# DLRM tower: seven one-hot tables instead of eight, three one-hot buffers, turn copies split by block between ScalarE and VectorE, a finer TensorE interleave, and a last bounce shared by two DMA queues

A Trainium2 kernel in raw Bass, reviewed for correctness before it was run.

## The reference

~~~python
import numpy as np
import jax
import jax.numpy as jnp
def _softmax(x, axis=-1):
    return jax.nn.softmax(x, axis=axis)
def _gelu(x):
    return jax.nn.gelu(x, approximate=True)
def _silu(x):
    return jax.nn.silu(x)
def _sigmoid(x):
    return jax.nn.sigmoid(x)
def _layernorm(x, axis=-1, eps=1e-05):
    m = jnp.mean(x, axis=axis, keepdims=True)
    v = jnp.var(x, axis=axis, keepdims=True)
    return (x - m) / jnp.sqrt(v + eps)
def _scatter_add(tgt, idx, src, axis=0):
    return tgt.at[idx].add(src)
def _segment_sum(src, seg, n):
    return jax.ops.segment_sum(src, seg, n)
kernel_name = 'mk_dlrm_tower_d1_rec_r8_f4760c'
def setup_inputs(seed: int=0):
    np.random.seed(seed)
    _w = jnp.asarray
    def _rec_inputs():
        import jax
        import jax.numpy as jnp
        _tk = jax.random.key(seed)
        ids = jnp.stack([jax.random.randint(jax.random.fold_in(_tk, 200 + f), (2048,), 0, v, jnp.int32) for f, v in enumerate([125000, 1000, 12500, 1250, 1000, 1250, 1250, 1250, 12500, 12500, 1250, 1000, 1250, 12500, 1250, 1000, 1250, 1000, 12500, 1250, 12500, 12500, 1000, 1250, 1250, 1250])], axis=1)
        tbl_0 = 0.05 * jax.random.normal(jax.random.fold_in(_tk, 500 + 0), (125000, 128), jnp.float32)
        tbl_1 = 0.05 * jax.random.normal(jax.random.fold_in(_tk, 500 + 1), (1000, 128), jnp.float32)
        tbl_2 = 0.05 * jax.random.normal(jax.random.fold_in(_tk, 500 + 2), (12500, 128), jnp.float32)
        tbl_3 = 0.05 * jax.random.normal(jax.random.fold_in(_tk, 500 + 3), (1250, 128), jnp.float32)
        tbl_4 = 0.05 * jax.random.normal(jax.random.fold_in(_tk, 500 + 4), (1000, 128), jnp.float32)
        tbl_5 = 0.05 * jax.random.normal(jax.random.fold_in(_tk, 500 + 5), (1250, 128), jnp.float32)
        tbl_6 = 0.05 * jax.random.normal(jax.random.fold_in(_tk, 500 + 6), (1250, 128), jnp.float32)
        tbl_7 = 0.05 * jax.random.normal(jax.random.fold_in(_tk, 500 + 7), (1250, 128), jnp.float32)
        tbl_8 = 0.05 * jax.random.normal(jax.random.fold_in(_tk, 500 + 8), (12500, 128), jnp.float32)
        tbl_9 = 0.05 * jax.random.normal(jax.random.fold_in(_tk, 500 + 9), (12500, 128), jnp.float32)
        tbl_10 = 0.05 * jax.random.normal(jax.random.fold_in(_tk, 500 + 10), (1250, 128), jnp.float32)
        tbl_11 = 0.05 * jax.random.normal(jax.random.fold_in(_tk, 500 + 11), (1000, 128), jnp.float32)
        tbl_12 = 0.05 * jax.random.normal(jax.random.fold_in(_tk, 500 + 12), (1250, 128), jnp.float32)
        tbl_13 = 0.05 * jax.random.normal(jax.random.fold_in(_tk, 500 + 13), (12500, 128), jnp.float32)
        tbl_14 = 0.05 * jax.random.normal(jax.random.fold_in(_tk, 500 + 14), (1250, 128), jnp.float32)
        tbl_15 = 0.05 * jax.random.normal(jax.random.fold_in(_tk, 500 + 15), (1000, 128), jnp.float32)
        tbl_16 = 0.05 * jax.random.normal(jax.random.fold_in(_tk, 500 + 16), (1250, 128), jnp.float32)
        tbl_17 = 0.05 * jax.random.normal(jax.random.fold_in(_tk, 500 + 17), (1000, 128), jnp.float32)
        tbl_18 = 0.05 * jax.random.normal(jax.random.fold_in(_tk, 500 + 18), (12500, 128), jnp.float32)
        tbl_19 = 0.05 * jax.random.normal(jax.random.fold_in(_tk, 500 + 19), (1250, 128), jnp.float32)
        tbl_20 = 0.05 * jax.random.normal(jax.random.fold_in(_tk, 500 + 20), (12500, 128), jnp.float32)
        tbl_21 = 0.05 * jax.random.normal(jax.random.fold_in(_tk, 500 + 21), (12500, 128), jnp.float32)
        tbl_22 = 0.05 * jax.random.normal(jax.random.fold_in(_tk, 500 + 22), (1000, 128), jnp.float32)
        tbl_23 = 0.05 * jax.random.normal(jax.random.fold_in(_tk, 500 + 23), (1250, 128), jnp.float32)
        tbl_24 = 0.05 * jax.random.normal(jax.random.fold_in(_tk, 500 + 24), (1250, 128), jnp.float32)
        tbl_25 = 0.05 * jax.random.normal(jax.random.fold_in(_tk, 500 + 25), (1250, 128), jnp.float32)
        _rk = jax.random.fold_in(_tk, 7)
        r_dense_features = -0.000520686 + 1.00062 * jax.random.normal(jax.random.fold_in(_rk, 101), (2048, 128), jnp.float32)
        W_top1 = 0.0405887 * jax.random.normal(jax.random.fold_in(_tk, 801), (607, 512), jnp.float32)
        W_top2 = 0.0441942 * jax.random.normal(jax.random.fold_in(_tk, 802), (512, 256), jnp.float32)
        W_top3 = 0.0625 * jax.random.normal(jax.random.fold_in(_tk, 803), (256, 1), jnp.float32)
        b_top1 = jnp.zeros((512,), jnp.float32)
        b_top2 = jnp.zeros((256,), jnp.float32)
        return (r_dense_features, ids, tbl_0, tbl_1, tbl_2, tbl_3, tbl_4, tbl_5, tbl_6, tbl_7, tbl_8, tbl_9, tbl_10, tbl_11, tbl_12, tbl_13, tbl_14, tbl_15, tbl_16, tbl_17, tbl_18, tbl_19, tbl_20, tbl_21, tbl_22, tbl_23, tbl_24, tbl_25, W_top1, b_top1, W_top2, b_top2, W_top3)
    r_dense_features, ids, tbl_0, tbl_1, tbl_2, tbl_3, tbl_4, tbl_5, tbl_6, tbl_7, tbl_8, tbl_9, tbl_10, tbl_11, tbl_12, tbl_13, tbl_14, tbl_15, tbl_16, tbl_17, tbl_18, tbl_19, tbl_20, tbl_21, tbl_22, tbl_23, tbl_24, tbl_25, W_top1, b_top1, W_top2, b_top2, W_top3 = _rec_inputs()
    def _L0_rec_setup():
        import jax, jax.numpy as jnp
        import numpy as np
        B, F, D = (2048, 26, 128)
        key = jax.random.key(seed)
        k1, k2 = jax.random.split(key)
        dense_features = jax.random.normal(k1, (B, D), dtype=jnp.float32)
        sparse_values = jax.random.normal(k2, (B, F, D), dtype=jnp.float32)
        return {'dense_features': dense_features, 'sparse_values': sparse_values}
    _L0_rec_all = _L0_rec_setup()
    _L0_rec_in = {k: v for k, v in _L0_rec_all.items() if k in ()}
    del _L0_rec_all
    return {'r_dense_features': r_dense_features, 'ids': ids, 'tbl_0': tbl_0, 'tbl_1': tbl_1, 'tbl_2': tbl_2, 'tbl_3': tbl_3, 'tbl_4': tbl_4, 'tbl_5': tbl_5, 'tbl_6': tbl_6, 'tbl_7': tbl_7, 'tbl_8': tbl_8, 'tbl_9': tbl_9, 'tbl_10': tbl_10, 'tbl_11': tbl_11, 'tbl_12': tbl_12, 'tbl_13': tbl_13, 'tbl_14': tbl_14, 'tbl_15': tbl_15, 'tbl_16': tbl_16, 'tbl_17': tbl_17, 'tbl_18': tbl_18, 'tbl_19': tbl_19, 'tbl_20': tbl_20, 'tbl_21': tbl_21, 'tbl_22': tbl_22, 'tbl_23': tbl_23, 'tbl_24': tbl_24, 'tbl_25': tbl_25, 'W_top1': W_top1, 'b_top1': b_top1, 'W_top2': W_top2, 'b_top2': b_top2, 'W_top3': W_top3}
def reference(r_dense_features, ids, tbl_0, tbl_1, tbl_2, tbl_3, tbl_4, tbl_5, tbl_6, tbl_7, tbl_8, tbl_9, tbl_10, tbl_11, tbl_12, tbl_13, tbl_14, tbl_15, tbl_16, tbl_17, tbl_18, tbl_19, tbl_20, tbl_21, tbl_22, tbl_23, tbl_24, tbl_25, W_top1, b_top1, W_top2, b_top2, W_top3):
    import jax
    import jax.numpy as jnp
    def _L0_rec_ref(dense_features, sparse_values):
        import jax, jax.numpy as jnp
        import numpy as np
        B, F, D = (2048, 26, 128)
        sd = jnp.einsum('bfd,bd->bf', sparse_values, dense_features)
        ss = jnp.einsum('bfd,bgd->bfg', sparse_values, sparse_values)
        iu, ju = jnp.triu_indices(F, k=1)
        pairs = ss[:, iu, ju]
        return jnp.concatenate([dense_features, sd, pairs], axis=1)
    e = jnp.stack([tbl_0[ids[:, 0]], tbl_1[ids[:, 1]], tbl_2[ids[:, 2]], tbl_3[ids[:, 3]], tbl_4[ids[:, 4]], tbl_5[ids[:, 5]], tbl_6[ids[:, 6]], tbl_7[ids[:, 7]], tbl_8[ids[:, 8]], tbl_9[ids[:, 9]], tbl_10[ids[:, 10]], tbl_11[ids[:, 11]], tbl_12[ids[:, 12]], tbl_13[ids[:, 13]], tbl_14[ids[:, 14]], tbl_15[ids[:, 15]], tbl_16[ids[:, 16]], tbl_17[ids[:, 17]], tbl_18[ids[:, 18]], tbl_19[ids[:, 19]], tbl_20[ids[:, 20]], tbl_21[ids[:, 21]], tbl_22[ids[:, 22]], tbl_23[ids[:, 23]], tbl_24[ids[:, 24]], tbl_25[ids[:, 25]]], axis=1)
    z = _L0_rec_ref(r_dense_features, e)
    z = z.reshape(z.shape[0], -1)
    h = jnp.concatenate([z, r_dense_features], axis=1)
    h = jnp.maximum(h @ W_top1 + b_top1, 0.0)
    h = jnp.maximum(h @ W_top2 + b_top2, 0.0)
    y = h @ W_top3
    return y
_drawn_inputs = setup_inputs
def setup_inputs(seed=0):
    import zlib
    import numpy as np
    out = dict(_drawn_inputs(seed))
    spreads = {'b_top1': (0.0, 0.1), 'b_top2': (0.0, 0.1)}
    factors = {}
    for name, (base, spread) in spreads.items():
        noise = np.random.default_rng([zlib.crc32(name.encode()), seed]).standard_normal(out[name].shape)
        drawn = base * np.exp(spread * noise) if base else spread * noise
        out[name] = jnp.asarray(drawn.astype(out[name].dtype))
    for name, factor in factors.items():
        out[name] = (out[name] * factor).astype(out[name].dtype)
    return out
~~~

## The kernel before

This version passed the check below.

~~~python
from contextlib import ExitStack
import numpy as np
import concourse.bass as bass
from concourse import mybir
F32 = mybir.dt.float32
F32R = mybir.dt.float32r
I32 = mybir.dt.int32
ALU = mybir.AluOpType
ACT = mybir.ActivationFunctionType
P = 128
BLOCKS = 2
NQ = 4
QP = P // NQ
QUAD = 4
CHUNK = 8
CHUNKS = QP // CHUNK
PICKED = 8
ID_LOADS = 2
def split_features(table_rows):
    by_rows = sorted(range(len(table_rows)), key=lambda f: (table_rows[f], f))
    return sorted(by_rows[PICKED:]), by_rows[:PICKED]
def pair_order(n):
    order = []
    for k in range(1, n // 2 + 2):
        for i in range(n - 1 if k <= n // 2 else n // 2):
            order.append((i, i + k) if i + k < n else (i + 1, i + k - n))
    return order
def tile_rows(table_rows):
    return max(d for d in range(1, P + 1) if table_rows % d == 0)
def dlrm_tower(nc, x, gather_ids, pick_ids, gather_tables, pick_tables, w_dense, w_pairs, b1, w2, b2,
               w3, out):
    batch, gathers = gather_ids.shape
    picks = pick_ids.shape[0]
    n = gathers + 1 + picks
    round_samples = BLOCKS * P
    rounds = batch // round_samples
    sq = round_samples // NQ
    quads = -(-(gathers + 1) // QUAD)
    kt_rows, kt_n, hidden1 = w_pairs.shape
    m1 = hidden1 // P
    hidden2 = w2.shape[2]
    m2 = hidden2 // P
    half = n // 2
    ids_each = picks // ID_LOADS
    pick_rows = [tile_rows(t.shape[0]) for t in pick_tables]
    pick_tiles = [t.shape[0] // r for t, r in zip(pick_tables, pick_rows)]
    most_tiles = max(pick_tiles)
    tile_counts = sorted(set(pick_tiles))
    assert x.shape[1] == P and batch % round_samples == 0 and n <= QP and n % 2 == 1
    assert kt_rows * kt_n == n * (n - 1) // 2 and m1 == 4 and m2 == 2
    assert picks % (2 * ID_LOADS) == 0 and rounds >= 4
    per_round = picks + BLOCKS * quads
    def quad_event(a, k):
        return picks + a * quads + k
    by_act = [e < picks or (e - picks) % 2 == 0 for e in range(per_round)]
    act_events, dve_events = sum(by_act), per_round - sum(by_act)
    chunks = BLOCKS * CHUNKS
    def quad_columns(k):
        return range(QUAD * k, min(QUAD * k + QUAD, gathers + 1))
    pair_loads, row = [], 0
    for k in range(1, half + 2):
        i, left = 0, (n - 1 if k <= half else half)
        while left:
            count = min(left, kt_rows - row % kt_rows)
            pair_loads.append((row // kt_rows, row % kt_rows, k, i, count))
            row, i, left = row + count, i + count, left - count
    gram_dram = nc.dram_tensor("gram_scratch", (n, n, round_samples), F32).ap()
    gram_flat = gram_dram.rearrange("i j s -> (i j) s")
    with ExitStack() as ctx:
        def sb(name, shape, dt=F32):
            return ctx.enter_context(nc.sbuf_tensor(name, shape, dt))
        def psum(name, shape):
            return ctx.enter_context(nc.psum_tensor(name, shape, F32))
        def sem(name):
            return ctx.enter_context(nc.semaphore(name))
        ident = sb("ident", [P, P])
        idx = [sb(f"idx{a}", [P, gathers], I32) for a in range(BLOCKS)]
        rows = [sb(f"rows{a}", [P, gathers + 1, P]) for a in range(BLOCKS)]
        turned = [sb(f"turned{a}", [P, QP, NQ, QP]) for a in range(BLOCKS)]
        xt = sb("xt", [P, NQ, BLOCKS, QP])
        gram = sb("gram", [P, n, BLOCKS, QP])
        pairs = sb("pairs", [kt_rows, kt_n, round_samples])
        h1 = sb("h1", [P, m1, round_samples])
        h2 = sb("h2", [P, m2, round_samples])
        y_row = sb("y_row", [1, round_samples])
        wd = sb("wd", [P, 2, hidden1])
        wds = sb("wds", [P, hidden1])
        wp = sb("wp", [kt_rows, kt_n, hidden1])
        w2s = sb("w2s", [P, m1, hidden2])
        w3s = sb("w3s", [P, m2])
        b1s = sb("b1s", [P, m1])
        b2s = sb("b2s", [P, m2])
        staged = [sb(f"staged{b}", [P, most_tiles, P]) for b in range(2)]
        table_hi = [sb(f"table_hi{j}", [P, pick_tiles[j], P], F32R) for j in range(picks)]
        table_lo = [sb(f"table_lo{j}", [P, pick_tiles[j], P], F32R) for j in range(picks)]
        id_rows = [sb(f"id_rows{h}", [P, ids_each, round_samples], I32) for h in range(ID_LOADS)]
        one_hot = [sb(f"one_hot{b}", [P, most_tiles, round_samples], F32R) for b in range(2)]
        row_int = {c: sb(f"row_int{c}", [P, c], I32) for c in tile_counts}
        row_of = {c: sb(f"row_of{c}", [P, c]) for c in tile_counts}
        turn_ps = [psum(f"turn_ps{b}", [P, QUAD, P]) for b in range(2)]
        gram_ps = [psum(f"gram_ps{b}", [P, CHUNK, P]) for b in range(2)]
        mlp_ps = [psum(f"mlp_ps{b}", [P, 2, round_samples]) for b in range(2)]
        ident_cleared = sem("ident_cleared")
        ident_ready = sem("ident_ready")
        row_int_ready = sem("row_int_ready")
        row_of_ready = sem("row_of_ready")
        pad_cleared = sem("pad_cleared")
        weights_loaded = sem("weights_loaded")
        wds_ready = sem("wds_ready")
        staged_loaded = [sem(f"staged_loaded{b}") for b in range(2)]
        table_hi_ready = sem("table_hi_ready")
        table_lo_ready = sem("table_lo_ready")
        id_rows_loaded = [sem(f"id_rows_loaded{h}") for h in range(ID_LOADS)]
        one_hot_ready = sem("one_hot_ready")
        idx_loaded = [sem(f"idx_loaded{a}") for a in range(BLOCKS)]
        x_loaded = [sem(f"x_loaded{a}") for a in range(BLOCKS)]
        gathered = [[sem(f"gathered{a}_{k}") for k in range(quads)] for a in range(BLOCKS)]
        turned_ps = sem("turned_ps")
        turned_act = sem("turned_act")
        turned_dve = sem("turned_dve")
        xt_ready = [sem(f"xt_ready{a}") for a in range(BLOCKS)]
        gram_done = sem("gram_done")
        gram_act = sem("gram_act")
        gram_dve = sem("gram_dve")
        gram_stored = sem("gram_stored")
        pairs_loaded = sem("pairs_loaded")
        layer1_done = sem("layer1_done")
        h1_ready = sem("h1_ready")
        layer2_done = sem("layer2_done")
        h2_ready = sem("h2_ready")
        layer3_done = sem("layer3_done")
        y_ready = sem("y_ready")
        y_stored = sem("y_stored")
        weight_loads = 6
        block = ctx.enter_context(nc.Block())
        @block.sync
        def _(sp):
            def load_block(r, a, first):
                if not first:
                    sp.wait_ge(turned_ps, (r - 1) * per_round + quad_event(a, quads - 1) + 1)
                at = r * round_samples + a * P
                sp.dma_start(idx[a][:, :], gather_ids[bass.ds(at, P), :]).then_inc(idx_loaded[a], 16)
                sp.dma_start(rows[a][:, gathers, :], x[bass.ds(at, P), :]).then_inc(x_loaded[a], 16)
            def load_ids(r, h, first):
                if not first:
                    sp.wait_ge(one_hot_ready, (r - 1) * picks + (h + 1) * ids_each)
                mine = pick_ids[h * ids_each:(h + 1) * ids_each, bass.ds(r * round_samples, round_samples)]
                sp.dma_start(id_rows[h][:, :, :], mine.unsqueeze(0).to_broadcast([P, ids_each, round_samples])
                             ).then_inc(id_rows_loaded[h], 16)
            def load_table(j):
                if j >= 2:
                    sp.wait_ge(table_lo_ready, j - 1)
                sp.dma_start(staged[j % 2][0:pick_rows[j], 0:pick_tiles[j], :].rearrange("p t d -> p (t d)"),
                             pick_tables[j].rearrange("(p t) d -> p (t d)", p=pick_rows[j])
                             ).then_inc(staged_loaded[j % 2], 16)
            def bounce(r, first):
                sp.wait_ge(gram_act, (r + 1) * chunks)
                sp.wait_ge(gram_dve, (r + 1) * chunks)
                if not first:
                    sp.wait_ge(pairs_loaded, r * 16 * len(pair_loads))
                for q in range(NQ):
                    sp.dma_start(gram_dram[:, :, q * sq:(q + 1) * sq],
                                 gram[q * QP:q * QP + n, :, :, :].rearrange("i j a g -> i j (a g)")
                                 ).then_inc(gram_stored, 16)
                if not first:
                    sp.wait_ge(layer1_done, r * 2)
                sp.wait_ge(gram_stored, (r + 1) * 16 * NQ)
                for t, at, k, i, count in pair_loads:
                    start = i * (n + 1) + k
                    sp.dma_start(pairs[at:at + count, t, :],
                                 gram_flat[start:start + (count - 1) * (n + 1) + 1:n + 1, :]
                                 ).then_inc(pairs_loaded, 16)
            def store_y(r):
                sp.wait_ge(y_ready, r + 1)
                sp.dma_start(out.rearrange("b o -> o b")[:, bass.ds(r * round_samples, round_samples)],
                             y_row[:, :]).then_inc(y_stored, 16)
            load_block(0, 0, True)
            load_ids(0, 0, True)
            load_table(0)
            load_table(1)
            load_block(0, 1, True)
            for h in range(1, ID_LOADS):
                load_ids(0, h, True)
            for j in range(2, picks):
                load_table(j)
            for to, of in ((wd[:, :, :], w_dense), (wp[:, :, :], w_pairs), (w2s[:, :, :], w2),
                           (w3s[:, :], w3), (b1s[:, :], b1), (b2s[:, :], b2)):
                sp.dma_start(to, of).then_inc(weights_loaded, 16)
            for h in range(ID_LOADS):
                load_ids(1, h, False)
            for a in range(BLOCKS):
                load_block(1, a, False)
            def round_(r, first):
                bounce(r, first)
                for h in range(ID_LOADS):
                    load_ids(r + 2, h, False)
                load_block(r + 2, 0, False)
                store_y(r)
                load_block(r + 2, 1, False)
            round_(0, True)
            with sp.Fori(1, rounds - 2) as r:
                round_(r, False)
            for r in range(rounds - 2, rounds):
                bounce(r, False)
                store_y(r)
            sp.wait_ge(y_stored, rounds * 16)
        @block.gpsimd
        def _(pool):
            nc.gpsimd.memset(ident[:, :], 0.0).then_inc(ident_cleared, 1)
            for c in tile_counts:
                nc.gpsimd.iota(row_int[c][:, :], [[1, c]], base=0, channel_multiplier=c
                               ).then_inc(row_int_ready, 1)
            pool.wait_ge(ident_cleared, 1)
            nc.gpsimd.affine_select(out=ident[:, :], in_=ident[:, :], compare_op=ALU.not_equal, fill=1.0,
                                    base=0, pattern=[[-1, P]], channel_multiplier=1).then_inc(ident_ready, 1)
            expected = [pool.alloc_register(f"idx_expected{a}") for a in range(BLOCKS)]
            for a in range(BLOCKS):
                pool.reg_mov(expected[a], 16)
            with pool.Fori(0, rounds):
                for a in range(BLOCKS):
                    pool.wait_ge(idx_loaded[a], pool.snap(expected[a]))
                    pool.reg_add(expected[a], expected[a], 16)
                    for f in range(gathers):
                        nc.gpsimd.indirect_dma_start(
                            rows[a][:, f, :], None, gather_tables[f],
                            bass.IndirectOffsetOnAxis(idx[a][:, f:f + 1], 0),
                        ).then_inc(gathered[a][f // QUAD], 16)
        @block.tensor
        def _(pe):
            def bank_free(r, e, first):
                if e < 2 and first:
                    return
                back = (e - 2) % per_round
                mine = [i for i in range(back + 1) if by_act[i] == by_act[back]]
                count = len(mine) - (0 if e >= 2 else act_events if by_act[back] else dve_events)
                pe.wait_ge(turned_act if by_act[back] else turned_dve,
                           r * (act_events if by_act[back] else dve_events) + count)
            def pick(r, j, first):
                pe.wait_ge(one_hot_ready, r * picks + j + 1)
                if first:
                    pe.wait_ge(table_lo_ready, j + 1)
                bank_free(r, j, first)
                tall = pick_rows[j]
                for t in range(pick_tiles[j]):
                    for part in (table_hi[j], table_lo[j]):
                        last = nc.tensor.matmul(
                            turn_ps[j % 2][:, 0:BLOCKS, :].rearrange("d a s -> d (a s)"),
                            part[0:tall, t, :], one_hot[j % 2][0:tall, t, :],
                            start=(t == 0 and part is table_hi[j]),
                            stop=(t == pick_tiles[j] - 1 and part is table_lo[j]))
                last.then_inc(turned_ps, 1)
            def turn(r, a, k, first):
                e = quad_event(a, k)
                pe.wait_ge(gathered[a][k], (r + 1) * 16 * len([c for c in quad_columns(k) if c < gathers]))
                if k == quads - 1:
                    pe.wait_ge(x_loaded[a], (r + 1) * 16)
                bank_free(r, e, first)
                for j, c in enumerate(quad_columns(k)):
                    last = nc.tensor.transpose(turn_ps[e % 2][:, j, :], rows[a][:, c, :], ident[:, :])
                last.then_inc(turned_ps, 1)
            def grams(r, a, first):
                done = quad_event(a, quads - 1) + 1
                pe.wait_ge(turned_act, r * act_events + sum(by_act[:done]))
                pe.wait_ge(turned_dve, r * dve_events + done - sum(by_act[:done]))
                for c in range(CHUNKS):
                    m = a * CHUNKS + c
                    if not (first and m < 2):
                        pe.wait_ge(gram_act, r * chunks + m - 1)
                        pe.wait_ge(gram_dve, r * chunks + m - 1)
                    for g in range(CHUNK):
                        group = turned[a][:, c * CHUNK + g, :, :]
                        last = nc.tensor.matmul(gram_ps[m % 2][:, g, 0:NQ * n],
                                                group.rearrange("d q f -> d (q f)"), group[:, :, 0:n],
                                                start=True, stop=True)
                    last.then_inc(gram_done, 1)
            def layer1(r, first):
                xt_cols = xt[:, :, :, :].rearrange("d q a g -> d (q a g)")
                for a in range(BLOCKS):
                    pe.wait_ge(xt_ready[a], r + 1)
                pe.wait_ge(pairs_loaded, (r + 1) * 16 * len(pair_loads))
                for m in range(m1):
                    if not first and m == 2:
                        pe.wait_ge(y_ready, r)
                    cols = slice(m * P, (m + 1) * P)
                    o = mlp_ps[m // 2][:, m % 2, :]
                    nc.tensor.matmul(o, wds[:, cols], xt_cols, start=True, stop=False)
                    for t in range(kt_n):
                        last = nc.tensor.matmul(o, wp[:, t, cols], pairs[:, t, :],
                                                start=False, stop=(t == kt_n - 1))
                    if m % 2:
                        last.then_inc(layer1_done, 1)
            def layer2(r):
                pe.wait_ge(h1_ready, (r + 1) * m1)
                for m in range(m2):
                    for t in range(m1):
                        last = nc.tensor.matmul(mlp_ps[0][:, m, :], w2s[:, t, m * P:(m + 1) * P],
                                                h1[:, t, :], start=(t == 0), stop=(t == m1 - 1))
                last.then_inc(layer2_done, 1)
            def layer3(r):
                pe.wait_ge(h2_ready, (r + 1) * m2)
                for t in range(m2):
                    last = nc.tensor.matmul(mlp_ps[1][0:1, 0, :], w3s[:, t:t + 1], h2[:, t, :],
                                            start=(t == 0), stop=(t == m2 - 1))
                last.then_inc(layer3_done, 1)
            def round_(r, first, second):
                for j in range(picks):
                    pick(r, j, first)
                if not first:
                    layer1(r - 1, second)
                for k in range(quads):
                    turn(r, 0, k, first)
                if not first:
                    layer2(r - 1)
                grams(r, 0, first)
                if not first:
                    layer3(r - 1)
                for k in range(quads):
                    turn(r, 1, k, first)
                grams(r, 1, first)
            pe.wait_ge(ident_ready, 1)
            pe.wait_ge(pad_cleared, BLOCKS)
            round_(0, True, False)
            pe.wait_ge(wds_ready, 1)
            pe.wait_ge(weights_loaded, weight_loads * 16)
            round_(1, False, True)
            with pe.Fori(2, rounds) as r:
                round_(r, False, False)
            layer1(rounds - 1, False)
            layer2(rounds - 1)
            layer3(rounds - 1)
        def copy_quad(engine, copy, r, a, k):
            e = quad_event(a, k)
            count = len(quad_columns(k))
            engine.wait_ge(turned_ps, r * per_round + e + 1)
            if k == quads - 1:
                copy(xt[:, :, a, :],
                     turn_ps[e % 2][:, count - 1, :].rearrange("d (q g) -> d q g", q=NQ)
                     ).then_inc(xt_ready[a], 1)
            return copy(turned[a][:, :, :, QUAD * k:QUAD * k + count].rearrange("d g q f -> d f q g"),
                        turn_ps[e % 2][:, 0:count, :].rearrange("d f (q g) -> d f q g", q=NQ))
        def copy_gram(engine, copy, r, a, c, quadrants, first):
            m = a * CHUNKS + c
            engine.wait_ge(gram_done, r * chunks + m + 1)
            if m == 0 and not first:
                engine.wait_ge(gram_stored, r * 16 * NQ)
            for q in quadrants:
                last = copy(gram[q * QP:q * QP + n, :, a, c * CHUNK:(c + 1) * CHUNK],
                            gram_ps[m % 2][q * QP:q * QP + n, :, q * n:(q + 1) * n]
                            .rearrange("i g j -> i j g"))
            return last
        @block.scalar
        def _(act):
            def relu1(r):
                for m in range(m1):
                    if m % 2 == 0:
                        act.wait_ge(layer1_done, r * 2 + m // 2 + 1)
                    nc.scalar.activation(h1[:, m, :], mlp_ps[m // 2][:, m % 2, :], ACT.Relu,
                                         bias=b1s[:, m:m + 1]).then_inc(h1_ready, 1)
            def relu2(r):
                act.wait_ge(layer2_done, r + 1)
                for m in range(m2):
                    nc.scalar.activation(h2[:, m, :], mlp_ps[0][:, m, :], ACT.Relu,
                                         bias=b2s[:, m:m + 1]).then_inc(h2_ready, 1)
            def copy_picked(r, j):
                act.wait_ge(turned_ps, r * per_round + j + 1)
                for a in range(BLOCKS):
                    last = nc.scalar.copy(
                        turned[a][:, :, :, gathers + 1 + j].rearrange("d g q -> d q g"),
                        turn_ps[j % 2][:, a, :].rearrange("d (q g) -> d q g", q=NQ))
                last.then_inc(turned_act, 1)
            def quads_and_grams(r, a, first):
                for k in range(quads):
                    if by_act[quad_event(a, k)]:
                        copy_quad(act, nc.scalar.copy, r, a, k).then_inc(turned_act, 1)
                if a == 0 and not first:
                    relu2(r - 1)
                for c in range(CHUNKS):
                    copy_gram(act, nc.scalar.copy, r, a, c, (0, 1), first).then_inc(gram_act, 1)
            for j in range(picks):
                act.wait_ge(staged_loaded[j % 2], 16 * (j // 2 + 1))
                tall, tiles = pick_rows[j], pick_tiles[j]
                nc.scalar.copy(table_hi[j][0:tall, :, :], staged[j % 2][0:tall, 0:tiles, :]
                               ).then_inc(table_hi_ready, 1)
                if j:
                    copy_picked(0, j - 1)
            copy_picked(0, picks - 1)
            for a in range(BLOCKS):
                quads_and_grams(0, a, True)
            act.wait_ge(weights_loaded, weight_loads * 16)
            with act.Fori(1, rounds) as r:
                for j in range(picks):
                    copy_picked(r, j)
                relu1(r - 1)
                for a in range(BLOCKS):
                    quads_and_grams(r, a, False)
            relu1(rounds - 1)
            relu2(rounds - 1)
        @block.vector
        def _(dve):
            def mark_rows(r, j, first):
                h = j // ids_each
                if j % ids_each == 0:
                    dve.wait_ge(id_rows_loaded[h], (r + 1) * 16)
                if not (first and j < 2):
                    dve.wait_ge(turned_ps, r * per_round + j - 1 if j >= 2 else
                                (r - 1) * per_round + picks + j - 1)
                tall = pick_rows[j]
                for t in range(pick_tiles[j]):
                    last = nc.vector.tensor_scalar(
                        one_hot[j % 2][0:tall, t, :], id_rows[h][0:tall, j % ids_each, :],
                        row_of[pick_tiles[j]][0:tall, t:t + 1], None, ALU.is_equal)
                last.then_inc(one_hot_ready, 1)
            def copy_y(r, first):
                dve.wait_ge(layer3_done, r + 1)
                if not first:
                    dve.wait_ge(y_stored, r * 16)
                nc.vector.tensor_copy(
                    y_row[:, :].rearrange("o (a q g) -> o a q g", a=BLOCKS, q=NQ),
                    mlp_ps[1][0:1, 0, :].rearrange("o (q a g) -> o a q g", q=NQ, a=BLOCKS),
                ).then_inc(y_ready, 1)
            def quads_and_grams(r, a, first):
                for k in range(quads):
                    if not by_act[quad_event(a, k)]:
                        copy_quad(dve, nc.vector.tensor_copy, r, a, k).then_inc(turned_dve, 1)
                for c in range(CHUNKS):
                    copy_gram(dve, nc.vector.tensor_copy, r, a, c, (2, 3), first).then_inc(gram_dve, 1)
            def round_(r, first, second, last):
                if not first:
                    for j in range(2, picks):
                        mark_rows(r, j, False)
                quads_and_grams(r, 0, first)
                if not first:
                    copy_y(r - 1, second)
                if not last:
                    for j in range(2):
                        mark_rows(r + 1, j, False)
                quads_and_grams(r, 1, first)
            dve.wait_ge(row_int_ready, len(tile_counts))
            for c in tile_counts:
                nc.vector.tensor_copy(row_of[c][:, :], row_int[c][:, :]).then_inc(row_of_ready, 1)
            for a in range(BLOCKS):
                nc.vector.memset(turned[a][:, :, :, n:QP], 0.0).then_inc(pad_cleared, 1)
            dve.wait_ge(row_of_ready, len(tile_counts))
            for j in range(picks):
                mark_rows(0, j, True)
                dve.wait_ge(table_hi_ready, j + 1)
                tall, tiles = pick_rows[j], pick_tiles[j]
                nc.vector.tensor_tensor(table_lo[j][0:tall, :, :], staged[j % 2][0:tall, 0:tiles, :],
                                        table_hi[j][0:tall, :, :], ALU.subtract).then_inc(table_lo_ready, 1)
            dve.wait_ge(weights_loaded, weight_loads * 16)
            nc.vector.tensor_tensor(wds[:, :], wd[:, 0, :], wd[:, 1, :], ALU.add).then_inc(wds_ready, 1)
            round_(0, True, False, False)
            round_(1, False, True, False)
            with dve.Fori(2, rounds - 1) as r:
                round_(r, False, False, False)
            round_(rounds - 1, False, False, True)
            copy_y(rounds - 1, False)
def kernel(**inputs):
    import concourse.bacc as _bacc
    from concourse.bass_utils import run_bass_kernel_spmd as _run
    ids = np.asarray(inputs["ids"])
    features = ids.shape[1]
    tables = [np.asarray(inputs[f"tbl_{f}"]) for f in range(features)]
    w1 = np.asarray(inputs["W_top1"])
    dense = inputs["r_dense_features"].shape[1]
    gathered, picked = split_features([t.shape[0] for t in tables])
    of_pair = {(f, features): dense + f for f in range(features)}
    row = dense + features
    for i in range(features):
        for j in range(i + 1, features):
            of_pair[i, j] = row
            row += 1
    column = [*gathered, features, *picked]
    order = [of_pair[tuple(sorted((column[i], column[j])))] for i, j in pair_order(features + 1)]
    tiles = -(-len(order) // P)
    def tiled(a, t):
        return a.reshape(t, a.shape[0] // t, -1).transpose(1, 0, 2)
    def columns(a):
        return np.asarray(a).reshape(-1, P).T
    arrays = {
        "x": inputs["r_dense_features"], "gather_ids": ids[:, gathered], "pick_ids": ids[:, picked].T,
        **{f"tbl_{f}": t for f, t in enumerate(tables)},
        "w_dense": np.stack([w1[:dense], w1[row:]], axis=1), "w_pairs": tiled(w1[order], tiles),
        "b1": columns(inputs["b_top1"]), "w2": tiled(np.asarray(inputs["W_top2"]), w1.shape[1] // P),
        "b2": columns(inputs["b_top2"]), "w3": columns(inputs["W_top3"]),
    }
    arrays = {k: np.ascontiguousarray(v) for k, v in arrays.items()}
    nc = _bacc.Bacc("TRN2", target_bir_lowering=False, num_devices=1)
    aps = {k: nc.dram_tensor(k, v.shape, mybir.dt.from_np(v.dtype), kind="ExternalInput").ap()
           for k, v in arrays.items()}
    out = nc.dram_tensor("out", (ids.shape[0], 1), F32, kind="ExternalOutput").ap()
    dlrm_tower(nc, aps["x"], aps["gather_ids"], aps["pick_ids"], [aps[f"tbl_{f}"] for f in gathered],
               [aps[f"tbl_{f}"] for f in picked], aps["w_dense"], aps["w_pairs"], aps["b1"], aps["w2"],
               aps["b2"], aps["w3"], out)
    r = _run(nc, [arrays], core_ids=[0])
    return r.results[0]["out"]
~~~

## The change

The version moves one table from the one-hot path to the gather path, so the 19 gathered columns and the dense column fill five quads exactly. VectorE marks one-hot rows three picks ahead through a third buffer. ScalarE copies the picks and block 0's quads, and VectorE copies block 1's quads. TensorE mixes layer 1 with block 0's transposes and block 0's grams with block 1's transposes, trims the gram's stationary operand to the 123 columns in use, and the final DRAM bounce is split between the Sync and Activation queues.

~~~diff
--- before.py
+++ after.py
@@ -13,10 +13,11 @@
 QP = P // NQ
 QUAD = 4
 CHUNK = 8
 CHUNKS = QP // CHUNK
-PICKED = 8
+PICKED = 7
 ID_LOADS = 2
+AHEAD = 3
 def split_features(table_rows):
     by_rows = sorted(range(len(table_rows)), key=lambda f: (table_rows[f], f))
     return sorted(by_rows[PICKED:]), by_rows[:PICKED]
 def pair_order(n):
@@ -33,27 +34,28 @@
     picks = pick_ids.shape[0]
     n = gathers + 1 + picks
     round_samples = BLOCKS * P
     rounds = batch // round_samples
+    used = (NQ - 1) * QP + n
     sq = round_samples // NQ
     quads = -(-(gathers + 1) // QUAD)
     kt_rows, kt_n, hidden1 = w_pairs.shape
     m1 = hidden1 // P
     hidden2 = w2.shape[2]
     m2 = hidden2 // P
     half = n // 2
-    ids_each = picks // ID_LOADS
+    ids_each = -(-picks // ID_LOADS)
     pick_rows = [tile_rows(t.shape[0]) for t in pick_tables]
     pick_tiles = [t.shape[0] // r for t, r in zip(pick_tables, pick_rows)]
     most_tiles = max(pick_tiles)
     tile_counts = sorted(set(pick_tiles))
     assert x.shape[1] == P and batch % round_samples == 0 and n <= QP and n % 2 == 1
     assert kt_rows * kt_n == n * (n - 1) // 2 and m1 == 4 and m2 == 2
-    assert picks % (2 * ID_LOADS) == 0 and rounds >= 4
+    assert picks >= 2 * AHEAD > ids_each >= AHEAD and quads > CHUNKS >= m1 and rounds >= 4
     per_round = picks + BLOCKS * quads
     def quad_event(a, k):
         return picks + a * quads + k
-    by_act = [e < picks or (e - picks) % 2 == 0 for e in range(per_round)]
+    by_act = [e < quad_event(1, 0) for e in range(per_round)]
     act_events, dve_events = sum(by_act), per_round - sum(by_act)
     chunks = BLOCKS * CHUNKS
     def quad_columns(k):
         return range(QUAD * k, min(QUAD * k + QUAD, gathers + 1))
@@ -93,9 +95,9 @@
         staged = [sb(f"staged{b}", [P, most_tiles, P]) for b in range(2)]
         table_hi = [sb(f"table_hi{j}", [P, pick_tiles[j], P], F32R) for j in range(picks)]
         table_lo = [sb(f"table_lo{j}", [P, pick_tiles[j], P], F32R) for j in range(picks)]
         id_rows = [sb(f"id_rows{h}", [P, ids_each, round_samples], I32) for h in range(ID_LOADS)]
-        one_hot = [sb(f"one_hot{b}", [P, most_tiles, round_samples], F32R) for b in range(2)]
+        one_hot = [sb(f"one_hot{b}", [P, most_tiles, round_samples], F32R) for b in range(AHEAD)]
         row_int = {c: sb(f"row_int{c}", [P, c], I32) for c in tile_counts}
         row_of = {c: sb(f"row_of{c}", [P, c]) for c in tile_counts}
         turn_ps = [psum(f"turn_ps{b}", [P, QUAD, P]) for b in range(2)]
         gram_ps = [psum(f"gram_ps{b}", [P, CHUNK, P]) for b in range(2)]
@@ -132,8 +134,25 @@
         y_ready = sem("y_ready")
         y_stored = sem("y_stored")
         weight_loads = 6
         block = ctx.enter_context(nc.Block())
+        def bounce(engine, r, first, share=0, shares=1):
+            engine.wait_ge(gram_act, (r + 1) * chunks)
+            engine.wait_ge(gram_dve, (r + 1) * chunks)
+            if not first:
+                engine.wait_ge(pairs_loaded, r * 16 * len(pair_loads))
+            for q in range(share, NQ, shares):
+                engine.dma_start(gram_dram[:, :, q * sq:(q + 1) * sq],
+                                 gram[q * QP:q * QP + n, :, :, :].rearrange("i j a g -> i j (a g)")
+                                 ).then_inc(gram_stored, 16)
+            if not first:
+                engine.wait_ge(layer1_done, r * 2)
+            engine.wait_ge(gram_stored, (r + 1) * 16 * NQ)
+            for t, at, k, i, count in pair_loads[share::shares]:
+                start = i * (n + 1) + k
+                engine.dma_start(pairs[at:at + count, t, :],
+                                 gram_flat[start:start + (count - 1) * (n + 1) + 1:n + 1, :]
+                                 ).then_inc(pairs_loaded, 16)
         @block.sync
         def _(sp):
             def load_block(r, a, first):
                 if not first:
@@ -142,35 +161,21 @@
                 sp.dma_start(idx[a][:, :], gather_ids[bass.ds(at, P), :]).then_inc(idx_loaded[a], 16)
                 sp.dma_start(rows[a][:, gathers, :], x[bass.ds(at, P), :]).then_inc(x_loaded[a], 16)
             def load_ids(r, h, first):
                 if not first:
-                    sp.wait_ge(one_hot_ready, (r - 1) * picks + (h + 1) * ids_each)
-                mine = pick_ids[h * ids_each:(h + 1) * ids_each, bass.ds(r * round_samples, round_samples)]
-                sp.dma_start(id_rows[h][:, :, :], mine.unsqueeze(0).to_broadcast([P, ids_each, round_samples])
+                    sp.wait_ge(one_hot_ready, (r - 1) * picks + min((h + 1) * ids_each, picks))
+                mine = pick_ids[h * ids_each:min((h + 1) * ids_each, picks),
+                                bass.ds(r * round_samples, round_samples)]
+                count = mine.shape[0]
+                sp.dma_start(id_rows[h][:, 0:count, :],
+                             mine.unsqueeze(0).to_broadcast([P, count, round_samples])
                              ).then_inc(id_rows_loaded[h], 16)
             def load_table(j):
                 if j >= 2:
                     sp.wait_ge(table_lo_ready, j - 1)
                 sp.dma_start(staged[j % 2][0:pick_rows[j], 0:pick_tiles[j], :].rearrange("p t d -> p (t d)"),
                              pick_tables[j].rearrange("(p t) d -> p (t d)", p=pick_rows[j])
                              ).then_inc(staged_loaded[j % 2], 16)
-            def bounce(r, first):
-                sp.wait_ge(gram_act, (r + 1) * chunks)
-                sp.wait_ge(gram_dve, (r + 1) * chunks)
-                if not first:
-                    sp.wait_ge(pairs_loaded, r * 16 * len(pair_loads))
-                for q in range(NQ):
-                    sp.dma_start(gram_dram[:, :, q * sq:(q + 1) * sq],
-                                 gram[q * QP:q * QP + n, :, :, :].rearrange("i j a g -> i j (a g)")
-                                 ).then_inc(gram_stored, 16)
-                if not first:
-                    sp.wait_ge(layer1_done, r * 2)
-                sp.wait_ge(gram_stored, (r + 1) * 16 * NQ)
-                for t, at, k, i, count in pair_loads:
-                    start = i * (n + 1) + k
-                    sp.dma_start(pairs[at:at + count, t, :],
-                                 gram_flat[start:start + (count - 1) * (n + 1) + 1:n + 1, :]
-                                 ).then_inc(pairs_loaded, 16)
             def store_y(r):
                 sp.wait_ge(y_ready, r + 1)
                 sp.dma_start(out.rearrange("b o -> o b")[:, bass.ds(r * round_samples, round_samples)],
                              y_row[:, :]).then_inc(y_stored, 16)
@@ -190,20 +195,21 @@
                 load_ids(1, h, False)
             for a in range(BLOCKS):
                 load_block(1, a, False)
             def round_(r, first):
-                bounce(r, first)
+                bounce(sp, r, first)
                 for h in range(ID_LOADS):
                     load_ids(r + 2, h, False)
                 load_block(r + 2, 0, False)
                 store_y(r)
                 load_block(r + 2, 1, False)
             round_(0, True)
             with sp.Fori(1, rounds - 2) as r:
                 round_(r, False)
-            for r in range(rounds - 2, rounds):
-                bounce(r, False)
-                store_y(r)
+            bounce(sp, rounds - 2, False)
+            store_y(rounds - 2)
+            bounce(sp, rounds - 1, False, 0, 2)
+            store_y(rounds - 1)
             sp.wait_ge(y_stored, rounds * 16)
         @block.gpsimd
         def _(pool):
             nc.gpsimd.memset(ident[:, :], 0.0).then_inc(ident_cleared, 1)
@@ -229,13 +235,13 @@
         def _(pe):
             def bank_free(r, e, first):
                 if e < 2 and first:
                     return
-                back = (e - 2) % per_round
-                mine = [i for i in range(back + 1) if by_act[i] == by_act[back]]
-                count = len(mine) - (0 if e >= 2 else act_events if by_act[back] else dve_events)
+                back = e - 2 if e >= 2 else max(i for i in range(per_round) if i % 2 == e % 2)
+                each = act_events if by_act[back] else dve_events
+                count = sum(by_act[i] == by_act[back] for i in range(back + 1))
                 pe.wait_ge(turned_act if by_act[back] else turned_dve,
-                           r * (act_events if by_act[back] else dve_events) + count)
+                           r * each + count - (0 if e >= 2 else each))
             def pick(r, j, first):
                 pe.wait_ge(one_hot_ready, r * picks + j + 1)
                 if first:
                     pe.wait_ge(table_lo_ready, j + 1)
@@ -244,9 +250,9 @@
                 for t in range(pick_tiles[j]):
                     for part in (table_hi[j], table_lo[j]):
                         last = nc.tensor.matmul(
                             turn_ps[j % 2][:, 0:BLOCKS, :].rearrange("d a s -> d (a s)"),
-                            part[0:tall, t, :], one_hot[j % 2][0:tall, t, :],
+                            part[0:tall, t, :], one_hot[j % AHEAD][0:tall, t, :],
                             start=(t == 0 and part is table_hi[j]),
                             stop=(t == pick_tiles[j] - 1 and part is table_lo[j]))
                 last.then_inc(turned_ps, 1)
             def turn(r, a, k, first):
@@ -257,39 +263,40 @@
                 bank_free(r, e, first)
                 for j, c in enumerate(quad_columns(k)):
                     last = nc.tensor.transpose(turn_ps[e % 2][:, j, :], rows[a][:, c, :], ident[:, :])
                 last.then_inc(turned_ps, 1)
-            def grams(r, a, first):
+            def block_copied(r, a):
                 done = quad_event(a, quads - 1) + 1
                 pe.wait_ge(turned_act, r * act_events + sum(by_act[:done]))
-                pe.wait_ge(turned_dve, r * dve_events + done - sum(by_act[:done]))
-                for c in range(CHUNKS):
-                    m = a * CHUNKS + c
-                    if not (first and m < 2):
-                        pe.wait_ge(gram_act, r * chunks + m - 1)
-                        pe.wait_ge(gram_dve, r * chunks + m - 1)
-                    for g in range(CHUNK):
-                        group = turned[a][:, c * CHUNK + g, :, :]
-                        last = nc.tensor.matmul(gram_ps[m % 2][:, g, 0:NQ * n],
-                                                group.rearrange("d q f -> d (q f)"), group[:, :, 0:n],
-                                                start=True, stop=True)
-                    last.then_inc(gram_done, 1)
-            def layer1(r, first):
-                xt_cols = xt[:, :, :, :].rearrange("d q a g -> d (q a g)")
-                for a in range(BLOCKS):
-                    pe.wait_ge(xt_ready[a], r + 1)
-                pe.wait_ge(pairs_loaded, (r + 1) * 16 * len(pair_loads))
-                for m in range(m1):
-                    if not first and m == 2:
-                        pe.wait_ge(y_ready, r)
-                    cols = slice(m * P, (m + 1) * P)
-                    o = mlp_ps[m // 2][:, m % 2, :]
-                    nc.tensor.matmul(o, wds[:, cols], xt_cols, start=True, stop=False)
-                    for t in range(kt_n):
-                        last = nc.tensor.matmul(o, wp[:, t, cols], pairs[:, t, :],
-                                                start=False, stop=(t == kt_n - 1))
-                    if m % 2:
-                        last.then_inc(layer1_done, 1)
+                if a:
+                    pe.wait_ge(turned_dve, r * dve_events + done - sum(by_act[:done]))
+            def grams(r, a, c, first):
+                m = a * CHUNKS + c
+                if not (first and m < 2):
+                    pe.wait_ge(gram_act, r * chunks + m - 1)
+                    pe.wait_ge(gram_dve, r * chunks + m - 1)
+                for g in range(CHUNK):
+                    group = turned[a][:, c * CHUNK + g, :, :]
+                    last = nc.tensor.matmul(gram_ps[m % 2][0:used, g, 0:NQ * n],
+                                            group.rearrange("d q f -> d (q f)")[:, 0:used],
+                                            group[:, :, 0:n], start=True, stop=True)
+                last.then_inc(gram_done, 1)
+            def layer1(r, m, first):
+                if m == 0:
+                    for a in range(BLOCKS):
+                        pe.wait_ge(xt_ready[a], r + 1)
+                    pe.wait_ge(pairs_loaded, (r + 1) * 16 * len(pair_loads))
+                if not first and m == 2:
+                    pe.wait_ge(y_ready, r)
+                cols = slice(m * P, (m + 1) * P)
+                o = mlp_ps[m // 2][:, m % 2, :]
+                nc.tensor.matmul(o, wds[:, cols], xt[:, :, :, :].rearrange("d q a g -> d (q a g)"),
+                                 start=True, stop=False)
+                for t in range(kt_n):
+                    last = nc.tensor.matmul(o, wp[:, t, cols], pairs[:, t, :],
+                                            start=False, stop=(t == kt_n - 1))
+                if m % 2:
+                    last.then_inc(layer1_done, 1)
             def layer2(r):
                 pe.wait_ge(h1_ready, (r + 1) * m1)
                 for m in range(m2):
                     for t in range(m1):
@@ -304,29 +311,35 @@
                 last.then_inc(layer3_done, 1)
             def round_(r, first, second):
                 for j in range(picks):
                     pick(r, j, first)
-                if not first:
-                    layer1(r - 1, second)
                 for k in range(quads):
+                    if k < m1 and not first:
+                        layer1(r - 1, k, second)
                     turn(r, 0, k, first)
                 if not first:
                     layer2(r - 1)
-                grams(r, 0, first)
+                block_copied(r, 0)
+                for c in range(CHUNKS):
+                    grams(r, 0, c, first)
+                    turn(r, 1, c, first)
                 if not first:
                     layer3(r - 1)
-                for k in range(quads):
+                for k in range(CHUNKS, quads):
                     turn(r, 1, k, first)
-                grams(r, 1, first)
+                block_copied(r, 1)
+                for c in range(CHUNKS):
+                    grams(r, 1, c, first)
             pe.wait_ge(ident_ready, 1)
             pe.wait_ge(pad_cleared, BLOCKS)
             round_(0, True, False)
             pe.wait_ge(wds_ready, 1)
             pe.wait_ge(weights_loaded, weight_loads * 16)
             round_(1, False, True)
             with pe.Fori(2, rounds) as r:
                 round_(r, False, False)
-            layer1(rounds - 1, False)
+            for m in range(m1):
+                layer1(rounds - 1, m, False)
             layer2(rounds - 1)
             layer3(rounds - 1)
         def copy_quad(engine, copy, r, a, k):
             e = quad_event(a, k)
@@ -349,12 +362,11 @@
                             .rearrange("i g j -> i j g"))
             return last
         @block.scalar
         def _(act):
-            def relu1(r):
-                for m in range(m1):
-                    if m % 2 == 0:
-                        act.wait_ge(layer1_done, r * 2 + m // 2 + 1)
+            def relu1(r, bank):
+                act.wait_ge(layer1_done, r * 2 + bank + 1)
+                for m in range(2 * bank, 2 * bank + 2):
                     nc.scalar.activation(h1[:, m, :], mlp_ps[m // 2][:, m % 2, :], ACT.Relu,
                                          bias=b1s[:, m:m + 1]).then_inc(h1_ready, 1)
             def relu2(r):
                 act.wait_ge(layer2_done, r + 1)
@@ -367,48 +379,51 @@
                     last = nc.scalar.copy(
                         turned[a][:, :, :, gathers + 1 + j].rearrange("d g q -> d q g"),
                         turn_ps[j % 2][:, a, :].rearrange("d (q g) -> d q g", q=NQ))
                 last.then_inc(turned_act, 1)
-            def quads_and_grams(r, a, first):
+            def after_picks(r, first):
                 for k in range(quads):
-                    if by_act[quad_event(a, k)]:
-                        copy_quad(act, nc.scalar.copy, r, a, k).then_inc(turned_act, 1)
-                if a == 0 and not first:
+                    copy_quad(act, nc.scalar.copy, r, 0, k).then_inc(turned_act, 1)
+                    if k % 2 == 0 and k < m1 and not first:
+                        relu1(r - 1, k // 2)
+                if not first:
                     relu2(r - 1)
-                for c in range(CHUNKS):
-                    copy_gram(act, nc.scalar.copy, r, a, c, (0, 1), first).then_inc(gram_act, 1)
+                for a in range(BLOCKS):
+                    for c in range(CHUNKS):
+                        copy_gram(act, nc.scalar.copy, r, a, c, (0, 1), first).then_inc(gram_act, 1)
             for j in range(picks):
                 act.wait_ge(staged_loaded[j % 2], 16 * (j // 2 + 1))
                 tall, tiles = pick_rows[j], pick_tiles[j]
                 nc.scalar.copy(table_hi[j][0:tall, :, :], staged[j % 2][0:tall, 0:tiles, :]
                                ).then_inc(table_hi_ready, 1)
                 if j:
                     copy_picked(0, j - 1)
             copy_picked(0, picks - 1)
-            for a in range(BLOCKS):
-                quads_and_grams(0, a, True)
+            after_picks(0, True)
             act.wait_ge(weights_loaded, weight_loads * 16)
             with act.Fori(1, rounds) as r:
                 for j in range(picks):
                     copy_picked(r, j)
-                relu1(r - 1)
-                for a in range(BLOCKS):
-                    quads_and_grams(r, a, False)
-            relu1(rounds - 1)
+                after_picks(r, False)
+            bounce(act, rounds - 1, False, 1, 2)
+            for bank in range(m1 // 2):
+                relu1(rounds - 1, bank)
             relu2(rounds - 1)
         @block.vector
         def _(dve):
             def mark_rows(r, j, first):
                 h = j // ids_each
                 if j % ids_each == 0:
                     dve.wait_ge(id_rows_loaded[h], (r + 1) * 16)
-                if not (first and j < 2):
-                    dve.wait_ge(turned_ps, r * per_round + j - 1 if j >= 2 else
-                                (r - 1) * per_round + picks + j - 1)
+                if j >= AHEAD:
+                    dve.wait_ge(turned_ps, r * per_round + j - AHEAD + 1)
+                elif not first:
+                    back = max(i for i in range(picks) if i % AHEAD == j)
+                    dve.wait_ge(turned_ps, (r - 1) * per_round + back + 1)
                 tall = pick_rows[j]
                 for t in range(pick_tiles[j]):
                     last = nc.vector.tensor_scalar(
-                        one_hot[j % 2][0:tall, t, :], id_rows[h][0:tall, j % ids_each, :],
+                        one_hot[j % AHEAD][0:tall, t, :], id_rows[h][0:tall, j % ids_each, :],
                         row_of[pick_tiles[j]][0:tall, t:t + 1], None, ALU.is_equal)
                 last.then_inc(one_hot_ready, 1)
             def copy_y(r, first):
                 dve.wait_ge(layer3_done, r + 1)
@@ -417,25 +432,28 @@
                 nc.vector.tensor_copy(
                     y_row[:, :].rearrange("o (a q g) -> o a q g", a=BLOCKS, q=NQ),
                     mlp_ps[1][0:1, 0, :].rearrange("o (q a g) -> o a q g", q=NQ, a=BLOCKS),
                 ).then_inc(y_ready, 1)
-            def quads_and_grams(r, a, first):
-                for k in range(quads):
-                    if not by_act[quad_event(a, k)]:
-                        copy_quad(dve, nc.vector.tensor_copy, r, a, k).then_inc(turned_dve, 1)
+            def quad(r, k):
+                copy_quad(dve, nc.vector.tensor_copy, r, 1, k).then_inc(turned_dve, 1)
+            def grams(r, a, c, first):
+                copy_gram(dve, nc.vector.tensor_copy, r, a, c, (2, 3), first).then_inc(gram_dve, 1)
+            def round_(r, first, second, last):
+                if not first:
+                    for j in range(AHEAD, picks):
+                        mark_rows(r, j, False)
+                if not last:
+                    for j in range(AHEAD):
+                        mark_rows(r + 1, j, False)
                 for c in range(CHUNKS):
-                    copy_gram(dve, nc.vector.tensor_copy, r, a, c, (2, 3), first).then_inc(gram_dve, 1)
-            def round_(r, first, second, last):
-                if not first:
-                    for j in range(2, picks):
-                        mark_rows(r, j, False)
-                quads_and_grams(r, 0, first)
+                    grams(r, 0, c, first)
+                    quad(r, c)
                 if not first:
                     copy_y(r - 1, second)
-                if not last:
-                    for j in range(2):
-                        mark_rows(r + 1, j, False)
-                quads_and_grams(r, 1, first)
+                for k in range(CHUNKS, quads):
+                    quad(r, k)
+                for c in range(CHUNKS):
+                    grams(r, 1, c, first)
             dve.wait_ge(row_int_ready, len(tile_counts))
             for c in tile_counts:
                 nc.vector.tensor_copy(row_of[c][:, :], row_int[c][:, :]).then_inc(row_of_ready, 1)
             for a in range(BLOCKS):
~~~

## The check

The check is the build for the chip, then a run in the instruction-level simulator with its race detector on. The run must end, and the outputs must be finite and agree with the reference within bounds. The ways it can end:

A. it passes
B. a data race: two accesses to the same memory (SBUF, PSUM or DRAM) that nothing orders, a PSUM bank conflict among them
C. a semaphore race: a wait that different increments can meet, or an increment or clear that is not ordered with a wait and can change what the wait sees
D. deadlock or hang: instructions wait on each other for ever, whether the build finds the cycle, the simulator stops, or the run times out
E. NaN or inf turns up in an output or on the way
F. wrong values: finite, but they differ from the reference by more than the check allows
G. a read of memory that was never written or still holds another tile's data, or an access out of bounds
H. the build refuses the kernel: no space, an operand or instruction that the hardware rules do not allow, or a check of the builder such as low-precision accumulation
I. the chip stops the program with an error

## The review, before the run

Constants: `picks`=7, `gathers`=19, n=27, `quads`=5, `CHUNKS`=4, `per_round`=17, `act_events`=12, `dve_events`=5, `rounds`=8, `ids_each`=4, `used`=123. The asserts hold: 7>=6>4>=3, 5>4>=4, and 117*3=351.

**turn_ps with an odd `per_round`.** Parity restarts each round, so event 16 and the next event 0 share bank 0. `back` gives 16 for e=0 and 15 for e=1. The waits become `turned_dve` >= 5r and 5r-1, which are right. For e=12 and 13, `turned_act` must reach 12r+11 and 12r+12. For e=14, `turned_dve` must reach 5r+1. ScalarE copies events 0..11 and VectorE 12..16, each in order, so the counts name the right copies.

**one_hot.** Picks use buffers 0,1,2,0,1,2,0. For j>=3, `r * per_round + j - AHEAD + 1` waits for pick j-3. Across rounds `back` is 6, 4, 5, the last users of buffers 0, 1, 2. Safe.

**id_rows.** The second load carries three rows into slots 0..2, which j=4..6 read. Reloads wait for 4 and 7 marks of the previous round, matching the VectorE order 3..6, then 0..2 of the next round.

**Deadlock.**
- VectorE now marks round r+1's first three before round r's grams. It needs `load_ids(r+1, 0)`, which follows `bounce(sp, r-1, ...)`. That bounce needs only round r-1's grams and layer1(r-2); the load itself needs mark 3 of round r, already issued.
- ScalarE runs quad 0, relu1 bank 0, quads 1 and 2, relu1 bank 1, quads 3 and 4. TensorE runs layer1 m before turn m. Turn 3 needs quad 1, which sits behind layer1 m=1, already done. Turn (1,0) needs quad 3, which sits behind layer1 m=3, also done.
- TensorE's grams c then turn (1,c) mirrors VectorE's `grams(r, 0, c, first)` then `quad(r, c)`. `copy_y` comes after quad 3, and layer3 comes after turn (1,3), before turn (1,4), which needs only quad 2. No cycle.

**xt, h1, h2, mlp_ps.** xt is rewritten at events 11 and 16, after layer1(r-1) m=3 in TensorE order. layer2 waits for four `h1_ready`. layer3's `h2_ready` wait frees `mlp_ps[0]` before the next layer1. `y_ready` guards m=2 on `mlp_ps[1]`. Each layer1 group closes before a turn, and turns use other banks.

**turned.** In each round only ScalarE fills `turned[0]`, so dropping the `turned_dve` wait for a=0 is sound. `turned[1]` receives disjoint columns from both engines, and a=1 waits for both. Overwrites wait on `turned_ps` events issued after the previous grams.

**Trimmed gram.** Output `[0:used, g, 0:NQ * n]` matches 123 stationary columns. Readers stop at partition 96+27=123. The pads inside the first three quadrants are still zeroed, so nothing unwritten is read.

**Shared last bounce.** Sync stores q=0,2 and ScalarE q=1,3, in disjoint columns. Both wait for all old pair loads before storing and for `gram_stored` >= 512 before loading. 512 needs all four stores, so increments from two queues leave no ambiguity. Neither queue can start round 7's loads before the other's earlier waits pass. layer1(7) waits for the full total.

**PSUM and SBUF.** PSUM takes 2+4+2=8 banks, as before. SBUF comes to about 197,200 bytes per partition, against roughly 196,200 before. One-hot adds 10,240, the dropped table returns 10,240, and `rows` adds 1,024. The Trainium skill's SBUF page gives about 208 KiB usable (212,992 bytes), so it fits. It would not fit in 192 KiB.

**Gathers and layout.** The last quad has three gathers plus x, and the wait counts three. Picks land at columns 20..26, matching `column`. Numerics are unchanged: the same hi/lo split and fp32 products.

Least trust: the last bounce, where two queues write interleaved pieces of `gram_scratch` and raise one semaphore. The element ranges are disjoint and the waits ask for complete totals.

A 88%, B 3%, C 2%, D 2%, E 0.5%, F 1%, G 0.5%, H 2.5%, I 0.5%

Forecast: A.

## The result

The version passed the check.

## Which parts matter

Each of these was run through the same check:

- the change without its part at lines 156 to 237 (from `def bounce(r, first):`) of the kernel before: failed with a data race ("RaceCondition: Single-core race (core 0) / WRITE(gram_scratch) without proper synchronization with prior op WRITE(gram_scratch) that updates gram_stored to 480, but this WRITE only waited on gram_stored >= 448. Both are SDMA packets (numbered per (queue, engine) ring, over the whole run, in the order their producers registered them): prior is packets on HWDGE queue of Activation (qActDynamicHW) engines 0,1,2,3,4,5,6,7,8 (#0 on engine 0); current is packets on HWDGE queue of SP (qSPDynamicHW) engines 0,1,2,3,4,5,6,7,8 (#202 on engine 0): different DMA que")

## Why

The last bounce is the place that the run with a part left out bears on. In the passing version Sync calls `bounce(sp, rounds - 1, False, 0, 2)` and ScalarE calls `bounce(act, rounds - 1, False, 1, 2)`. With NQ = 4, `for q in range(share, NQ, shares):` gives Sync q = 0, 2 and ScalarE q = 1, 3. These are disjoint column ranges of `gram_scratch`, so the stores need no order between the queues.

Leaving out lines 156 to 237 restores Sync's own `bounce` with `for q in range(NQ):` and its unsplit last rounds. The new shared `bounce` and ScalarE's call lie outside that range and stay. Both queues then write q = 1 and q = 3.

The numbers in the report fit. Seven rounds of four stores give 7 * 64 = 448, which is Sync's last wait on `gram_stored` before the final stores. The other write comes from the Activation queue and brings the count to 480, past anything Sync had waited for.

Reading back is safe because both halves wait for the full total, `engine.wait_ge(gram_stored, (r + 1) * 16 * NQ)`, which is 512 in the last round. A half that waited only for its own stores could load slices the other queue had not landed (not run). The 15 pair loads split 8 and 7, and `layer1` waits for all of them.

The left-out range also holds the edit to `bank_free`. For e = 0 the old form gives back = 15, although event 16 is the one that shares bank 0. By the code that alone should be harmless here. `block_copied(r, 1)` of the round before waits for `turned_dve` up to all five VectorE copies, so TensorE has already passed that point. For e >= 2 the two forms agree. No run isolates this edit.

The remaining places rest on the code alone.

- **one_hot across rounds.** `back = max(i for i in range(picks) if i % AHEAD == j)` gives 6, 4, 5, the last users of buffers 0, 1, 2. Taking `picks - AHEAD + j` instead would give 4 for j = 0, and buffer 0 could be rewritten while pick 6 still reads it (not run).
- **relu1 among the quads.** TensorE's order is `layer1` m = 0, turn 0, m = 1, turn 1, m = 2, turn 2, m = 3. ScalarE's order is quad 0, bank 0, quad 1, quad 2, bank 1. Suppose the earlier place were kept, with both banks before quad 0. ScalarE would stop at bank 1, waiting for m = 3, with quad 0 behind it. On TensorE m = 3 stands behind turn 2, which needs event 7, the copy of quad 0. Each would wait for the other (not run).
- **Block 1 against the grams.** TensorE issues grams c and then turn (1, c); VectorE copies gram c and then quad c. `layer3` stands before turn (1, 4), and `copy_y` stands after quad 3. Turn (1, 4) needs event 14, which is quad 2, so no cycle closes.
- **Trimmed gram.** `used` = 3 * 32 + 27 = 123, and the last reader stops at partition 96 + 27 = 123.

The pass covers the whole combination. It does not show which of these orders is the tightest, nor whether the extra buffer or the second queue saves time.

## On a chip

ScalarE and VectorE still read the same two banks of a `gram_ps` buffer, in quadrants 0 and 1 against 2 and 3. The Trainium skill's PSUM page measured different quadrants of one bank running clean, so no collision is expected there. Its DMA page says issuing from a second engine saves only issue time, so the gain from the split last bounce is open; nothing shown ran on a chip.

## The review in hindsight

The forecast was right, and the place named as least trusted is the one the run with a part left out breaks. The deciding step was "Sync stores q=0,2 and ScalarE q=1,3, in disjoint columns", together with the check that "512 needs all four stores". With the Sync half undone, the columns overlap and the race detector reports exactly that buffer.

One thing can be added, though the step itself was correct. The review checked the new `bank_free` waits as "right" for e = 0 and 1 but did not mention that `block_copied` already covers them. TensorE waits for all five VectorE copies before the previous round's last grams, so those two waits are a second guard. Seeing this would have shown that the odd `per_round`, although it looks dangerous, carries less risk here than the bounce.

## What to carry to other kernels

When one engine's DMA work is split over two queues, list the pieces each queue writes and check that they are disjoint, and change both halves together: leaving the old owner unsplit gave a write-write race here. Where both queues raise one semaphore, have readers wait for the full total of both, since an intermediate count does not tell which transfer has landed, and check that no later increment from either queue can help to reach that total early.
